# A change to a kernel

A Trainium2 kernel in raw Bass. Each change is traced through the code before it is run; then its result is given, and at the end why.

## The inputs

The reference program's inputs, by name, type and shape:

~~~text
x: float32 [128, 32, 256]
itok_B_1_198: int32 [128]
itok_Bx257_0_4111: int32 [128, 257]
itok_B_37_3939: int32 [128]
L0_cond_weights: float32 [200, 32, 32]
L1_cond_Wq: float32 [256, 256]
L1_cond_Wk: float32 [128, 256]
L1_cond_Wv: float32 [128, 256]
L1_cond_Wo: float32 [256, 256]
L1_cond_q_norm_scale: float32 [32]
L1_cond_k_norm_scale: float32 [32]
L1_cond_k_blocks: float32 [4112, 4, 16, 32]
L1_cond_v_blocks: float32 [4112, 4, 16, 32]
~~~

## The kernel

This version passes the check below. Parts that the changes do not touch are left out, as marked.

~~~python
import numpy as np
import concourse.bass as bass
from concourse import mybir
from contextlib import ExitStack
F32 = mybir.dt.float32
I32 = mybir.dt.int32
ALU = mybir.AluOpType
ACT = mybir.ActivationFunctionType
AX = mybir.AxisListType
P = 128
B, T, D = 128, 32, 256
H, G, HD = 8, 4, 32
H2 = H // G
HALF = HD // 2
BLOCK, WINDOW = 16, 128
NBLK = 257
CACHE = 16 * NBLK
CONDS = 200
EPS = 1e-6
THETA = 10000.0
SCALE = 256.0 ** (-0.5)
BW = G * BLOCK * HD
TOK = G * HD
TPS = P // T
NT = B // TPS
NG = NT // 2
SLOTS = 11
PADDED = 16
BACK = WINDOW // BLOCK
WR = 3
KEYS = SLOTS * BLOCK
CH = KEYS // 2
NW = WR * B
SPREAD = (0, 2, 1)
ORDER = (2, 0, 1)
SKIP = 65536.0
BIG = float(2.0 ** 100)
HUGE = 3.0e38
TWO_PI_A, TWO_PI_B = 6.28125, 0.0019350051879882812
TWO_PI_C = float(2 * np.pi - TWO_PI_A - TWO_PI_B)
ROUND = float(1.5 * 2 ** 23)
PI_IN = 3.1415925
def constants():
# ... lines 44 to 46 left out
    row = lambda a: np.tile(np.asarray(a, np.float64).reshape(1, -1), (P, 1))
    parts = {
        "ident": np.eye(P),
        "ones": np.ones((P, P)),
        "same_quadrant": (p[:, None] // T == p[None, :] // T),
        "token_of_seq": (p[:, None] % TPS == p[None, :] // T),
        "seq_of_slot": (p[:, None] % (2 * TPS) == row(np.arange(8))[:1] % 2 * TPS + row(np.arange(8))[:1] // 2),
        "in_group": (p[:, None] // 8 == np.arange(NG)[None, :]),
        "in_tile": (p[:, None] // TPS == np.arange(NT)[None, :]),
        "eye_t": (p[:, None] % T == np.arange(HD)[None, :]),
        "t": (p % T)[:, None],
# ... lines 58 to 67 left out
    at, n = {}, 0
    for name, a in parts.items():
        at[name] = (n, a.shape[1])
        n += a.shape[1]
    return np.concatenate([a.astype(np.float32) for a in parts.values()], axis=1), at
def build(nc, at, x, cond, table, kv_lens, l0_w, wq, wk, wv, wo, q_scale, k_scale, k_blocks, v_blocks, consts, out):
    with ExitStack() as ctx:
        def sb(name, cols, dt=F32):
            return ctx.enter_context(nc.sbuf_tensor(name, [P, cols], dt))
        def sem(name):
            return ctx.enter_context(nc.semaphore(name))
        l0_rows = nc.dram_tensor("l0_rows", (B, T * HD), F32, kind="Internal").ap()
        new_kv = nc.dram_tensor("new_kv", (B * T, 2 * TOK), F32, kind="Internal").ap()
        upd = [nc.dram_tensor(n, (NW, BW), F32, kind="Internal").ap() for n in ("updated_k", "updated_v")]
        X = sb("x_res", NT * D)
        Q = sb("q_rows", NT * D)
        CST = sb("consts", consts.shape[1])
        WO_T = sb("wo_t", H2 * D)
        WQ_T = sb("wq_t", 2 * D)[:, :]
        RSTD_Q = sb("rstd_q", NT * H)
        ROWS = sb("rows", NW + B)[:, :]
        small = sb("small", 520)
        ints = sb("ints", 120, I32)
        ARENA = sb("arena", 31744)
        def c(name, a=0, b=None):
            s, n = at[name]
            return CST[:, s + a:s + (n if b is None else b)]
# ... lines 95 to 97 left out
        def cut(n):
            s = used[0]
            used[0] += n
            return small[:, s:s + n]
# ... lines 102 to 111 left out
        def icut(n):
            s = n_cols[0]
            n_cols[0] += n
            return ints[:, s:s + n]
# ... lines 116 to 118 left out
        def region(s, n):
            return ARENA[:, s:s + n]
        BASE = [[region(4096 * j + 2048 * kv, BW) for kv in range(2)] for j in range(WR)]
        W_RAW = region(8192, 1536).rearrange("p (o d) -> p o d", d=D)
        TBL_I = ARENA[:, 9728:9728 + NBLK].bitcast(I32)
        TBL = region(9728 + NBLK, NBLK)
        ANG = [region(10242 + 512 * i, NT * HALF) for i in range(3)]
        R0 = 12288
        MERGE = [region(R0 + 4096 * j, BLOCK * 2 * TOK) for j in range(WR)]
        ROW = region(R0, NT * 2 * TOK).rearrange("p (j c) -> p j c", c=2 * TOK)
        A1 = R0 + 8192
        L0_W = region(A1, NT * HD).rearrange("p (j d) -> p j d", d=HD)
        W_DIAG = [region(A1 + 1024 + P * i, P) for i in range(8)]
        W_DIAG4 = [region(A1 + 1024 + 512 * i, 512).rearrange("p (j s d) -> p j s d", j=4, s=TPS) for i in range(2)]
        W_KV = region(A1 + 2048, 2 * D).rearrange("p (c n) -> p c n", c=2)
        X1S = [region(A1 + 2560 + D * i, D) for i in range(2)]
        X1T = [region(A1 + 3072 + D * i, D) for i in range(2)]
        SQ, TA, TB = (region(24576 + 1024 * i, 1024) for i in range(3))
        DIAG = SQ[:, 0:512]
        JUNK = [region(25600 + 2 * B * i, 2 * B) for i in range(8)]
        TABS = [region(27648 + 1024 * i, NT * HD).rearrange("p (j d) -> p j d", d=HD) for i in range(4)]
        COS_Q, SIN_Q, COS_K, SIN_K = TABS
        SS_K, SD_K = RSTD_Q[:, 0:NT * G], RSTD_Q[:, NT * G:2 * NT * G]
        def spare(at_, n):
            return Q[:, T * HD + at_:T * HD + at_ + n]
        MATCHES = spare(0, SLOTS * NW)
        CAND = spare(0, BLOCK * 2 * B).rearrange("p (o j b) -> p o j b", j=2, b=B)
        COVERS = spare(4224, BLOCK * B).rearrange("p (o b) -> p o b", b=B)
        EQ = spare(4224, WR * NW)
        SAME = [region(25600 + NW * i, NW) for i in range(2)]
        SAME_W = [region(25600 + NW * (2 + i), NW) for i in range(2)]
        LHS = [region(29696 + P * i, P) for i in range(2)]
        CODE = spare(4224 + 2048, WR * B)
        XQS = sb("xq_now", D)[:, :]
        XQT = [sb(f"xq_turned{i}", D)[:, :] for i in range(2)]
        KG = [region(8192, BW), region(20480, BW)]
        VG = [region(10240, BW), region(22528, BW)]
        KT = [region(12288, BW), region(4096, BW)]
        VT = [region(14336, BW), region(6144, BW)]
        PR = [region(H * KEYS * i, H * KEYS).rearrange("p (h k) -> p h k", k=KEYS) for i in range(2)]
        PT = [region(16384 + 2048 * i, 2048) for i in range(2)]
        QD = [region(24576 + 1024 * i, 1024).rearrange("p (h n) -> p h n", n=P) for i in range(2)]
        VR = [region(26624 + 1024 * i, 1024) for i in range(2)]
        AT = [region(28672 + D * i, D) for i in range(2)]
        R32 = [region(29184 + D * i, D) for i in range(2)]
        Y = [region(29696 + D * i, D) for i in range(2)]
        QS = [region(30208 + D * i, D) for i in range(2)]
        RB = region(30720, D)
        MASK = [region(30976 + KEYS * i, KEYS) for i in range(2)]
        LOWER = region(31328, KEYS)
        NMAX = [region(31504 + H * i, H) for i in range(2)]
        SUMS = [region(31520 + H * i, H) for i in range(2)]
        PS = [ctx.enter_context(nc.psum_tensor(f"bank{i}", [P, 512], F32)) for i in range(8)]
        S_BANK = ((0, 1, 2, 0), (1, 2, 0, 1))
        S_AGO = ((2, 2, 5, 3), (3, 3, 3, 3))
        O_PS, R_PS, Y_PS = PS[6][:, 0:D], PS[7][:, 0:D], PS[7][:, D:2 * D]
        consts_in, ints_in, w_in, wo_in, gain_in, l0_got, l0_kept, l0_first_in, l0_in = (sem(n) for n in (
            "consts_in", "ints_in", "w_in", "wo_in", "gain_in", "l0_got", "l0_kept", "l0_first_in", "l0_in"))
        x_first_in, x_in, cond_in = sem("x_first_in"), sem("x_in"), sem("cond_in")
        dve_step = sem("dve_step")
        spread_rhs, spread_ps, diag_set, rows_ps, rows_set = (sem(n) for n in (
            "spread_rhs", "spread_ps", "diag_set", "rows_ps", "rows_set"))
        win_set, base_set, lhs_set, idx_ps, idx_set = (sem(n) for n in (
            "win_set", "base_set", "lhs_set", "idx_ps", "idx_set"))
        turned, kept_w, angles, sines, cosines, gains, tables_q, tables_k = (sem(n) for n in (
            "turned", "kept_w", "angles", "sines", "cosines", "gains", "tables_q", "tables_k"))
        l0_w_set, w_diag_set, l0_done, x1s_set, x1_kept, x1_turned, x1t_set, kv_done, kv_kept = (sem(n) for n in (
            "l0_w_set", "w_diag_set", "l0_done", "x1s_set", "x1_kept", "x1_turned", "x1t_set", "kv_done", "kv_kept"))
        k_squared, k_summed, k_root, k_inverted, k_scaled_pool, k_scaled, kv_stored = (sem(n) for n in (
            "k_squared", "k_summed", "k_root", "k_inverted", "k_scaled_pool", "k_scaled", "kv_stored"))
        xq_set, xq_turned, xqt_set, q_done, q_kept = (sem(n) for n in (
            "xq_set", "xq_turned", "xqt_set", "q_done", "q_kept"))
        base_in = [sem(f"base_in{j}") for j in range(WR)]
        won_in = [sem(f"won_in{j}") for j in range(WR)]
        laid_k, laid_v, merged_k, merged_v = (sem(n) for n in (
            "laid_k", "laid_v", "merged_k", "merged_v"))
        laid_first, merged_last = sem("laid_first"), sem("merged_last")
        upd_k_stored, upd_v_stored = ([sem(f"upd_{kv}_stored{j}") for j in range(WR)] for kv in "kv")
        q_squared, q_summed, q_root, q_rstd = (sem(n) for n in ("q_squared", "q_summed", "q_root", "q_rstd"))
        k_in = [sem(f"k_in{i}") for i in range(2)]
        v_in = [sem(f"v_in{i}") for i in range(2)]
        kt_set, vt_set, q_scaled, qd_set, mask_set = (sem(n) for n in (
            "kt_set", "vt_set", "q_scaled", "qd_set", "mask_set"))
        scored, masked, probs, p_turned, p_kept, v_turned, v_kept = (sem(n) for n in (
            "scored", "masked", "probs", "p_turned", "p_kept", "v_turned", "v_kept"))
        inverted, r_set, r_spread, r_kept, summed_o, o_scaled, y_done, y_set = (sem(n) for n in (
            "inverted", "r_set", "r_spread", "r_kept", "summed_o", "o_scaled", "y_done", "y_set"))
        y_sent = [sem(f"y_sent{i}") for i in range(2)]
        KEY_CHUNKS = ((0, 8), (8, 16), (16, 24), (24, 28), (28, NT))
        KC = len(KEY_CHUNKS)
        ROOTS = [slice(G * KEY_CHUNKS[a][0], G * KEY_CHUNKS[b - 1][1]) for a, b in ((0, 2), (2, KC - 1), (KC - 1, KC))]
        QC, QN = 8, NT // 8
        def table_parts(cos_tab, sin_tab, g0):
            sin, cos = (a.rearrange("p (j f) -> p j f", f=HALF) for a in (ANG[1], ANG[2]))
            return [(tab[:, :, HALF * half:HALF * (half + 1)], trig,
                     qk_gain[:, g0 + g:g0 + g + HALF].unsqueeze(1).to_broadcast([P, NT, HALF]))
                    for tab, half, trig, g in ((cos_tab, 0, cos, 0), (cos_tab, 1, cos, HALF),
                                               (sin_tab, 0, sin, HD + HALF), (sin_tab, 1, sin, 0))]
        def lay(copy, merge, base, kv, done, *more):
            copy(merge.rearrange("p (o c) -> p o c", o=BLOCK)[:, :, TOK * kv:TOK * (kv + 1)]
                 .rearrange("p o (g d) -> p g o d", g=G),
                 base[kv].rearrange("p (g o d) -> p g o d", g=G, o=BLOCK), *more).then_inc(done, 1)
        def lay_back(copy, base, merge, kv, done, *more):
            copy(base[kv].rearrange("p (g o d) -> p g o d", g=G, o=BLOCK),
                 merge.rearrange("p (o c) -> p o c", o=BLOCK)[:, :, TOK * kv:TOK * (kv + 1)]
                 .rearrange("p o (g d) -> p g o d", g=G), *more).then_inc(done, 1)
        def keys_of_chunk(n):
            a, b = KEY_CHUNKS[n]
            return ROW[:, a:b, 0:TOK]
        def chunk_flat(buf, n):
            a, b = KEY_CHUNKS[n]
            return buf[:, 0:(b - a) * TOK].rearrange("p (j c) -> p j c", c=TOK)
        def chunk_of(buf, n):
            a, b = KEY_CHUNKS[n]
            return buf[:, 0:(b - a) * TOK].rearrange("p (j g d) -> p j g d", g=G, d=HD)
        def scale_keys(engine, n, done):
            a, b = KEY_CHUNKS[n]
            k4 = keys_of_chunk(n).rearrange("p j (g d) -> p j g d", d=HD)
            engine.tensor_tensor(k4, k4, SD_K[:, G * a:G * b].rearrange("p (j g) -> p j g", g=G)
                                 .unsqueeze(3).to_broadcast([P, b - a, G, HD]), ALU.mult).then_inc(done, 1)
        block = ctx.enter_context(nc.Block())
        @block.sync
        def _(sp):
# ... lines 242 to 249 left out
            sp.dma_start(l0_rows, Q[:, 0:T * HD]).then_inc(l0_kept, 16)
            x_tiles = x.rearrange("(j s) c t -> (s c) j t", s=TPS)
            def load_x(n):
                sp.dma_start(x3[:, 8 * n:8 * n + 8, :], x_tiles[:, 8 * n:8 * n + 8, :]).then_inc(x_in if n else x_first_in, 16)
            load_x(0)
            sp.wait_ge(l0_kept, 16)
            l0_tiles = l0_rows.rearrange("(j s) (c d) -> (s c) j d", s=TPS, d=HD)
            sp.dma_start(L0_W[:, 0:8, :], l0_tiles[:, 0:8, :]).then_inc(l0_first_in, 16)
            sp.dma_start(L0_W[:, 8:NT, :], l0_tiles[:, 8:NT, :]).then_inc(l0_in, 16)
            sp.dma_start(qk_gain[:, 0:HD], q_scale.rearrange("(o d) -> o d", o=1).to_broadcast([P, HD])).then_inc(gain_in, 16)
            sp.dma_start(qk_gain[:, 2 * HD:3 * HD], k_scale.rearrange("(o d) -> o d", o=1).to_broadcast([P, HD])).then_inc(gain_in, 16)
            for o in range(2):
                for e in range(H2):
# ... lines 263 to 267 left out
            def store_new(n, c0, c1):
                a, b = KEY_CHUNKS[n]
                sp.dma_start(new_rows[:, a:b, c0:c1], ROW[:, a:b, c0:c1]).then_inc(kv_stored, 16)
            def store_values(n):
                sp.wait_ge(kv_kept, KEY_CHUNKS[n][1])
                store_new(n, TOK, 2 * TOK)
# ... lines 274 to 282 left out
            for i, j in enumerate(ORDER):
# ... lines 284 to 292 left out
                sp.dma_start(upd[1][P * j:P * (j + 1), :], BASE[j][1]).then_inc(upd_v_stored[j], 16)
            out_tiles = out.rearrange("(j s) c t -> j (s c) t", s=TPS)
            with sp.Fori(0, NG) as g:
                for b2 in range(2):
# ... lines 297 to 302 left out
        def _(pool):
# ... lines 304 to 309 left out
            def add_eye(n):
                if n == 1:
                    pool.wait_ge(l0_in, 16)
                pool.tensor_tensor(L0_W[:, 8 * n:8 * n + 8, :], L0_W[:, 8 * n:8 * n + 8, :],
                                   c("eye_t").unsqueeze(1).to_broadcast([P, 8, HD]), ALU.add).then_inc(l0_w_set, 1)
                pool.wait_ge(l0_w_set, n + 1)
            def w_diag(q):
                if q >= 2:
                    pool.wait_ge(l0_done, 4 * (q - 1))
                wide = [P, 4, TPS, HD]
                pool.tensor_tensor(W_DIAG4[q % 2], L0_W[:, 4 * q:4 * q + 4, :].unsqueeze(2).to_broadcast(wide),
                                   c("same_quadrant").rearrange("p (s d) -> p s d", s=TPS).unsqueeze(1).to_broadcast(wide),
                                   ALU.mult).then_inc(w_diag_set, 1)
            def table_q(n):
                pool.tensor_tensor(*table_parts(COS_Q, SIN_Q, 0)[n], ALU.mult).then_inc(tables_q, 1)
            def key_squares(n):
                k = keys_of_chunk(n)
                pool.wait_ge(kv_kept, KEY_CHUNKS[n][1])
                if n:
                    pool.wait_ge(k_summed, n)
                pool.tensor_tensor(chunk_flat(SQ, n), k, k, ALU.mult).then_inc(k_squared, 1)
            def get_base(j):
                for kv, cache in enumerate((k_blocks, v_blocks)):
                    pool.indirect_dma_start(BASE[j][kv], None, cache.rearrange("n g o d -> n (g o d)"),
                                            bass.IndirectOffsetOnAxis(base_idx[:, j:j + 1], 0),
                                            bounds_check=CACHE - 1, oob_is_err=False).then_inc(base_in[j], 16)
# ... lines 336 to 360 left out
            def gather_cache(g, buf, got, cache):
                pool.indirect_dma_start(buf[g % 2], None, cache.rearrange("n g o d -> n (g o d)"),
                                        bass.IndirectOffsetOnAxis(idx_cache[:, g:g + 1], 0),
                                        bounds_check=CACHE - 1, oob_is_err=False).then_inc(got[g % 2], 16)
            keys, values = (KG, k_in, k_blocks, upd[0]), (VG, v_in, v_blocks, upd[1])
            pool.wait_ge(win_set, 1)
            pool.wait_ge(kv_stored, 16 * 2 * KC)
            for i, j in enumerate(ORDER):
                if i:
                    pool.wait_ge(laid_k, i)
                    pool.wait_ge(laid_v, i)
                else:
                    pool.wait_ge(laid_first, 2)
                for o in range(BLOCK):
                    pool.indirect_dma_start(MERGE[j][:, 2 * TOK * o:2 * TOK * (o + 1)], None, new_kv,
                                            bass.IndirectOffsetOnAxis(win_idx[:, BLOCK * j + o:BLOCK * j + o + 1], 0),
                                            bounds_check=B * T - 1, oob_is_err=False).then_inc(won_in[j], 16)
                if i >= 1:
                    if i == 1:
                        pool.wait_ge(idx_set, 2)
                        pool.wait_ge(upd_k_stored[ORDER[0]], 16)
                        pool.wait_ge(upd_v_stored[ORDER[0]], 16)
                    gather_cache(i - 1, *keys[:3])
                    gather_cache(i - 1, *values[:3])
            def gather_new(g, buf, got, new):
                pool.wait_ge(got[g % 2], 32 * (g // 2) + 16)
                pool.indirect_dma_start(buf[g % 2], None, new,
                                        bass.IndirectOffsetOnAxis(idx_upd[:, g:g + 1], 0),
                                        bounds_check=NW - 1, oob_is_err=False).then_inc(got[g % 2], 16)
            def scale_q(n):
                pool.tensor_tensor(QS[n % 2].rearrange("p (h d) -> p h d", d=HD),
                                   q3[:, n, :].rearrange("p (h d) -> p h d", d=HD),
                                   RSTD_Q[:, H * n:H * (n + 1)].unsqueeze(2).to_broadcast([P, H, HD]),
                                   ALU.mult).then_inc(q_scaled, 1)
            pool.wait_ge(q_rstd, QC)
            scale_q(0)
            scale_q(1)
            for g in range(2):
                for what, stored in ((keys, upd_k_stored), (values, upd_v_stored)):
                    if g == 0:
                        for j in range(WR):
                            pool.wait_ge(stored[j], 16)
                    gather_new(g, what[0], what[1], what[3])
            def asked(n):
                return n // 2 + 2, (keys, values)[n % 2]
            for n in range(NT - 2):
                if n >= 2:
                    g, (buf, got, cache, new) = asked(n - 2)
                    if g < NG:
                        gather_new(g, buf, got, new)
                g, (buf, got, cache, new) = asked(n)
                if g < NG:
                    if n % 2 == 0:
                        pool.wait_ge(kt_set, n + 2)
                    else:
                        pool.wait_ge(vt_set, n + 1)
                    gather_cache(g, buf, got, cache)
                pool.wait_ge(qd_set, n + 1)
                scale_q(n + 2)
        @block.vector
        def _(dve):
            steps = [0]
            def link(ins):
                steps[0] += 1
                ins.then_inc(dve_step, 1)
                dve.wait_ge(dve_step, steps[0])
            dve.wait_ge(ints_in, 32)
            link(dve.tensor_scalar(a_i, kv_i, 4, None, ALU.arith_shift_right))
            dve.tensor_copy(kv_f, kv_i).then_inc(dve_step, 1)
            dve.tensor_copy(TBL, TBL_I).then_inc(dve_step, 1)
            steps[0] += 2
            link(dve.tensor_copy(a_f, a_i))
            dve.wait_ge(consts_in, 16)
            dve.tensor_scalar(by_tile[:, 0:NT], c("in_tile"), kv_f, None, ALU.mult).then_inc(spread_rhs, 1)
            dve.tensor_scalar(by_tile[:, NT:2 * NT], c("in_tile"), a_f, None, ALU.mult).then_inc(spread_rhs, 1)
            link(dve.scalar_tensor_tensor(r_f, a_f, -float(BLOCK), kv_f, ALU.mult, ALU.add))
            link(dve.tensor_scalar(slot_no, c("slot"), a_f, -float(BACK), ALU.add, ALU.add))
            link(dve.tensor_scalar(slot_no, slot_no, 0.0, float(NBLK - 1), ALU.max, ALU.min))
            link(dve.memset(blk, SKIP))
            for s in range(SLOTS):
                dve.scalar_tensor_tensor(MATCHES[:, NBLK * s:NBLK * (s + 1)], c("column"), slot_no[:, s:s + 1], TBL,
                                         ALU.is_equal, ALU.mult, accum_out=blk[:, s:s + 1]).then_inc(dve_step, 1)
            steps[0] += SLOTS
            dve.wait_ge(dve_step, steps[0])
            for j in range(WR):
                dve.tensor_scalar(DIAG[:, B * j:B * (j + 1)], c("ident"), blk[:, BACK + SPREAD[j]:BACK + SPREAD[j] + 1], None,
                                  ALU.mult).then_inc(diag_set, 1)
            dve.tensor_scalar(DIAG[:, NW:NW + B], c("ident"), r_f, None, ALU.mult).then_inc(diag_set, 1)
            dve.tensor_copy(base_idx, blk[:, BACK:BACK + WR]).then_inc(base_set, 1)
            dve.wait_ge(spread_ps, 1)
            link(dve.tensor_scalar(pos, PS[6][:, 0:NT], c("t"), None, ALU.add))
            link(dve.scalar_tensor_tensor(hi, PS[6][:, NT:2 * NT], -float(BLOCK), pos, ALU.mult, ALU.add))
# ... lines 453 to 457 left out
            grid = lambda a: a.rearrange("p (j f) -> p j f", f=HALF)
            link(dve.tensor_tensor(grid(a0), pos.unsqueeze(2).to_broadcast([P, NT, HALF]),
                                   c("inv_freq").unsqueeze(1).to_broadcast([P, NT, HALF]), ALU.mult))
            link(dve.tensor_scalar(a1, a0, float(1 / (2 * np.pi)), ROUND, ALU.mult, ALU.add))
            link(dve.tensor_scalar(a1, a1, ROUND, None, ALU.subtract))
# ... lines 463 to 479 left out
            codes = [CODE[:, B * j:B * (j + 1)] for j in range(WR)]
            dve.tensor_tensor(COVERS, c("off").unsqueeze(2).to_broadcast(per_off),
                              r_row.unsqueeze(1).to_broadcast(per_off), ALU.is_ge).then_inc(dve_step, 1)
            steps[0] += 1
            link(dve.tensor_tensor(codes[0], c("first_code"), r_row, ALU.subtract))
# ... lines 485 to 487 left out
            dve.wait_ge(dve_step, steps[0])
            dve.tensor_tensor(CAND[:, :, 0, :], COVERS, codes[0].unsqueeze(1).to_broadcast(per_off), ALU.mult).then_inc(dve_step, 1)
            steps[0] += 1
            link(dve.scalar_tensor_tensor(CAND[:, :, 1, :], COVERS, 0.0, codes[2].unsqueeze(1).to_broadcast(per_off),
                                          ALU.is_equal, ALU.mult))
            for j in range(WR):
# ... lines 494 to 498 left out
            def last_writer(n, same, codes_, to):
                if n >= len(JUNK):
                    dve.wait_ge(dve_step, first + n - len(JUNK) + 1)
                dve.tensor_tensor_reduce(out=JUNK[n % len(JUNK)][:, 0:codes_.shape[-1]], in0=same, in1=codes_, scale=1.0,
                                         scalar=0.0, op0=ALU.mult, op1=ALU.max, accum_out=to).then_inc(dve_step, 1)
# ... lines 504 to 511 left out
            won3 = won.rearrange("p (j o) -> p j o", o=BLOCK)
            link(dve.tensor_tensor(won3, won3, won_whole.unsqueeze(2).to_broadcast([P, WR, BLOCK]), ALU.max))
            nobody = JUNK[0][:, 0:WR * BLOCK]
            link(dve.tensor_scalar(nobody, won, 0.0, SKIP, ALU.is_equal, ALU.mult))
            link(dve.tensor_tensor(won3, won3, c("off").unsqueeze(1).to_broadcast([P, WR, BLOCK]), ALU.add))
            dve.scalar_tensor_tensor(win_idx, won, -float(BLOCK + 1), nobody, ALU.add, ALU.add).then_inc(win_set, 1)
            dve.wait_ge(win_set, 1)
            def invert_roots(n):
                dve.wait_ge(k_root, n + 1)
                dve.reciprocal(SD_K[:, ROOTS[n]], SD_K[:, ROOTS[n]]).then_inc(k_inverted, 1)
            for n, (a, b) in enumerate(KEY_CHUNKS):
# ... lines 523 to 526 left out
                dve.wait_ge(kv_kept, b)
                dve.tensor_tensor(ta, k4, COS_K[:, a:b, :].unsqueeze(2).to_broadcast([P, b - a, G, HD]),
                                  ALU.mult).then_inc(dve_step, 1)
                for half in range(2):
                    dve.tensor_tensor(tb[:, :, :, HALF * half:HALF * (half + 1)],
                                      k4[:, :, :, HALF * (1 - half):HALF * (2 - half)],
                                      SIN_K[:, a:b, HALF * half:HALF * (half + 1)].unsqueeze(2)
                                      .to_broadcast([P, b - a, G, HALF]), ALU.mult).then_inc(dve_step, 1)
                steps[0] += 3
                dve.wait_ge(k_squared, n + 1)
                dve.tensor_reduce(SS_K[:, G * a:G * b], SQ[:, 0:(b - a) * TOK].rearrange("p (h d) -> p h d", d=HD), AX.X,
                                  ALU.add).then_inc(k_summed, 1)
                dve.wait_ge(dve_step, steps[0])
                link(dve.tensor_tensor(k4, ta, tb, ALU.add))
            invert_roots(1)
            dve.wait_ge(k_inverted, 2)
            for n in range(2, KC - 1):
                scale_keys(dve, n, k_scaled)
            invert_roots(2)
            dve.wait_ge(k_inverted, 3)
            scale_keys(dve, KC - 1, k_scaled)
            for s in range(SLOTS):
                same = SAME[s % 2]
                link(dve.tensor_scalar(same, ROWS[:, 0:NW], blk[:, s:s + 1], None, ALU.is_equal))
                dve.tensor_tensor_reduce(out=SAME_W[s % 2], in0=same, in1=c("writer"), scale=1.0, scalar=0.0,
                                         op0=ALU.mult, op1=ALU.max, accum_out=match[:, s:s + 1]).then_inc(dve_step, 1)
                steps[0] += 1
            dve.wait_ge(dve_step, steps[0])
            link(dve.tensor_scalar(miss, match, 0.0, SKIP, ALU.is_gt, ALU.mult))
            link(dve.tensor_tensor(blk[:, 0:SLOTS], blk[:, 0:SLOTS], miss, ALU.add))
            lhs = [a.rearrange("p (s k) -> p s k", k=PADDED) for a in LHS]
            place = c("seq_of_slot").unsqueeze(2).to_broadcast([P, 8, PADDED])
            link(dve.tensor_tensor(lhs[0], blk.unsqueeze(1).to_broadcast([P, 8, PADDED]), place, ALU.mult))
            link(dve.tensor_scalar(miss, match, 0.0, SKIP, ALU.is_equal, ALU.mult))
            link(dve.scalar_tensor_tensor(blk[:, 0:SLOTS], match, -1.0, miss, ALU.add, ALU.add))
            dve.tensor_tensor(lhs[1], blk.unsqueeze(1).to_broadcast([P, 8, PADDED]), place, ALU.mult).then_inc(lhs_set, 1)
            unit = dve.alloc_register("units_scored")
            dve.reg_mov(unit, 0)
            def spread_q(n, b2):
                dve.wait_ge(q_scaled, n + 1)
                for rg in range(TPS):
                    ins = dve.transpose(QD[b2][T * rg:T * (rg + 1), :, T * rg:T * (rg + 1)],
                                        QS[b2][T * rg:T * (rg + 1), :].rearrange("p (h d) -> p h d", d=HD))
                ins.then_inc(qd_set, 1)
            def mask_lower(n):
                dve.tensor_scalar(LOWER, c("neg_dist"), lo[:, bass.ds(n, 1)], 0.0, ALU.add, ALU.max).then_inc(mask_set, 1)
            def mask(n, b2):
                dve.wait_ge(mask_set, 2 * n + 1)
                dve.scalar_tensor_tensor(MASK[b2], c("dist"), hi[:, bass.ds(n, 1)], LOWER, ALU.subtract, ALU.max).then_inc(mask_set, 1)
            base = steps[0]
            def rotate_q(n):
                tiles = bass.ds(QN * n, QN)
                qt = q3[:, tiles, :].rearrange("p j (h d) -> p j h d", d=HD)
                ta, tb = (a.rearrange("p (j h d) -> p j h d", j=QN, h=H) for a in (TA, TB))
                wide = [P, QN, H, HD]
                dve.wait_ge(q_squared, n + 1)
                dve.tensor_reduce(ss, SQ.rearrange("p (h d) -> p h d", d=HD), AX.X, ALU.add).then_inc(q_summed, 1)
                dve.tensor_tensor(ta, qt, COS_Q[:, tiles, :].unsqueeze(2).to_broadcast(wide), ALU.mult).then_inc(dve_step, 1)
                for half in range(2):
                    dve.tensor_tensor(tb[:, :, :, HALF * half:HALF * (half + 1)],
                                      qt[:, :, :, HALF * (1 - half):HALF * (2 - half)],
                                      SIN_Q[:, tiles, HALF * half:HALF * (half + 1)].unsqueeze(2).to_broadcast([P, QN, H, HALF]),
                                      ALU.mult).then_inc(dve_step, 1)
                dve.wait_ge(dve_step, base + 4 * n + 3)
                dve.tensor_tensor(qt, ta, tb, ALU.add).then_inc(dve_step, 1)
                dve.wait_ge(q_root, n + 1)
                dve.reciprocal(RSTD_Q[:, bass.ds(QN * H * n, QN * H)], sd).then_inc(q_rstd, 1)
                dve.wait_ge(dve_step, base + 4 * n + 4)
            dve.wait_ge(tables_q, 4)
            dve.wait_ge(kv_stored, 16 * 2 * KC)
            for j in ORDER[1:]:
                dve.wait_ge(base_in[j], 32)
                lay(dve.tensor_copy, MERGE[j], BASE[j], 1, laid_v)
            def merge_v(j):
                dve.wait_ge(won_in[j], 16 * BLOCK)
                lay_back(dve.tensor_copy, BASE[j], MERGE[j], 1, merged_v)
            for (a, b), j in zip(((0, 2), (2, 5), (5, QC)), ORDER):
                with dve.Fori(a, b) as n:
                    rotate_q(n)
                if a == 0:
                    dve.wait_ge(idx_ps, 1)
                    dve.tensor_copy(idx_cache, PS[6][:, 0:NG]).then_inc(idx_set, 1)
                    dve.tensor_copy(idx_upd, PS[6][:, NG:2 * NG]).then_inc(idx_set, 1)
                if b < QC:
                    merge_v(j)
                else:
                    steps[0] = base + 4 * QC
                    for b2 in range(2):
                        link(dve.memset(QD[b2], 0.0))
                    mask_lower(0)
                    mask(0, 0)
                    spread_q(0, 0)
            def turn(buf, turned, got, done, g, p, half):
                dve.wait_ge(got[p], 16 * (g - p) + 32)
                cols = slice(BW // 2 * half, BW // 2 * (half + 1))
                dve.transpose(turned[p][:, cols].rearrange("p (g k o) -> p g o k", g=G // 2, o=BLOCK),
                              buf[p][:, cols].rearrange("p (g o d) -> p g o d", g=G // 2, d=HD)).then_inc(done, 1)
            def lower(n, b2, g):
                dve.wait_ge(mask_set, 2 * n + 2)
                dve.reg_add(unit, unit, 1)
                dve.wait_ge(merged_v, WR - 1)
                dve.wait_ge(scored, unit)
                for h2 in range(H2):
                    h = H2 * g + h2
                    dve.tensor_tensor_reduce(out=PR[b2][:, h, :], in0=PS[S_BANK[b2][g]][:, KEYS * h2:KEYS * (h2 + 1)],
                                             in1=MASK[b2], scale=1.0, scalar=HUGE, op0=ALU.add, op1=ALU.min,
                                             accum_out=NMAX[b2][:, h:h + 1]).then_inc(masked, 1)
            def invert(n, b2):
                dve.wait_ge(probs, 8 * n + 8)
                dve.reciprocal(SUMS[b2], SUMS[b2]).then_inc(inverted, 1)
            def repeat_r(n, b2):
                dve.wait_ge(inverted, n + 1)
                dve.tensor_copy(R32[b2].rearrange("p (e g d) -> p e g d", e=H2, g=G),
                                SUMS[b2].rearrange("p (g e) -> p e g", e=H2).unsqueeze(3)
                                .to_broadcast([P, H2, G, HD])).then_inc(r_set, 1)
            def scale_o(n, b2):
                dve.wait_ge(summed_o, n + 1)
                dve.wait_ge(r_kept, n + 1)
                dve.tensor_tensor(AT[b2], O_PS, RB, ALU.mult).then_inc(o_scaled, 1)
            def add_res(n, b2, sent):
                dve.wait_ge(y_done, n + 1)
                if sent is not None:
                    dve.wait_ge(y_sent[b2], sent)
                dve.tensor_tensor(Y[b2], Y_PS, X[:, bass.ds(D * n, D)], ALU.add).then_inc(y_set, 1)
            def stage(n, m, i):
                b2, p, loop = m % 2, m // 2 % 2, not isinstance(n, int)
                new, prev, old = loop or n < NT, loop or 1 <= n <= NT, loop or 2 <= n < NT + 2
                g = 2 * i + p
                more = loop or (new and (b2 == 0 or g + 1 < NG))
                if new:
                    lower(n, b2, 0)
                if loop or n >= 3:
                    sent = 16 * (g - 2 if b2 == 0 else g - 1)
                    add_res(n - 3, 1 - b2, sent if loop or n >= 5 else None)
                if loop or n + 1 < NT:
                    mask_lower(n + 1)
                    spread_q(n + 1, 1 - b2)
                if new:
                    lower(n, b2, 1)
                if prev:
                    invert(n - 1, 1 - b2)
                if loop or n + 1 < NT:
                    mask(n + 1, 1 - b2)
                if prev:
                    repeat_r(n - 1, 1 - b2)
                turn_args = ((VG, VT, v_in, vt_set, g, p), (KG, KT, k_in, kt_set, g + 1, 1 - p))[b2]
                if more:
                    turn(*turn_args, 0)
                if new:
                    lower(n, b2, 2)
                if old:
                    scale_o(n - 2, b2)
                if new:
                    lower(n, b2, 3)
                if more:
                    turn(*turn_args, 1)
            for half in range(2):
                turn(KG, KT, k_in, kt_set, 0, 0, half)
            for n in range(4):
                stage(n, n, 0)
            with dve.Fori(1, NT // 4 - 1) as i:
                for m in range(4):
                    stage(4 * i + m, m, i)
            for n in range(NT - 4, NT + 3):
                stage(n, n % 4, n // 4)
        @block.scalar
        def _(act):
            act.wait_ge(rows_ps, 1)
            act.activation(ROWS, PS[7][:, :], ACT.Copy).then_inc(rows_set, 1)
            for half in range(2):
# ... lines 697 to 702 left out
            def stage_x1(j, slot):
                act.wait_ge(l0_done, j + 1)
                act.activation(X1S[slot], PS[slot][:, 0:D], ACT.Copy).then_inc(x1s_set, 1)
            def keep_x1(j, slot):
                act.activation(X[:, bass.ds(D * j, D)], PS[slot][:, 0:D], ACT.Copy).then_inc(x1_kept, 1)
            def turned_x1(j, slot):
                act.wait_ge(x1_turned, j + 1)
                act.activation(X1T[slot], PS[2 + slot][:, 0:D], ACT.Copy).then_inc(x1t_set, 1)
            def keep_kv(j, slot):
                act.wait_ge(kv_done, j + 1)
                act.activation(ROW[:, bass.ds(j, 1), :].rearrange("p o c -> p (o c)"), PS[4 + slot][:, 0:D],
                               ACT.Copy).then_inc(kv_kept, 1)
            def root_keys(n, summed):
                act.wait_ge(k_summed, summed)
                act.activation(SD_K[:, ROOTS[n]], SS_K[:, ROOTS[n]], ACT.Sqrt, bias=c("eps"), scale=1.0 / HD).then_inc(k_root, 1)
            def tiles8(k):
                for u in range(8):
                    j, slot = 8 * k + u, u % 2
                    static = isinstance(k, int)
                    if static and j == ROOT_AT:
                        root_keys(0, 2)
                    turned_x1(j, slot)
                    if not static or j + 1 < NT:
                        stage_x1(j + 1, 1 - slot)
                        keep_x1(j + 1, 1 - slot)
                    if not static or j:
                        keep_kv(j - 1, 1 - slot)
            ROOT_AT = NT - 3
# ... lines 731 to 748 left out
            def stage_xq(j):
                act.activation(XQS, X[:, bass.ds(D * j, D)], ACT.Copy).then_inc(xq_set, 1)
            def turned_xq(j, slot):
                act.wait_ge(xq_turned, j + 1)
                act.activation(XQT[slot], PS[2 + slot][:, 0:D], ACT.Copy).then_inc(xqt_set, 1)
            def keep_q(j, slot):
                act.wait_ge(q_done, j + 1)
                act.activation(Q[:, bass.ds(D * j, D)], PS[4 + slot][:, 0:D], ACT.Copy).then_inc(q_kept, 1)
            def root_q(n):
                act.wait_ge(q_summed, n + 1)
                act.activation(sd, ss, ACT.Sqrt, bias=c("eps"), scale=1.0 / HD).then_inc(q_root, 1)
            def chunk_q(n):
                static = isinstance(n, int)
                for u in range(QN):
                    j, slot = QN * n + u, u % 2
                    turned_xq(j, slot)
                    if not static or j + 1 < NT:
                        stage_xq(j + 1)
                    if not static or j:
                        keep_q(j - 1, 1 - slot)
                    if u == 0 and (not static or n):
                        square_q(n - 1)
            def square_q(n):
                if not isinstance(n, int) or n:
                    root_q(n - 1)
                act.wait_ge(q_kept, QN * n + QN)
                act.activation(SQ, Q[:, bass.ds(QN * D * n, QN * D)], ACT.Square).then_inc(q_squared, 1)
            def merge_k(j):
                act.wait_ge(won_in[j], 16 * BLOCK)
                lay_back(act.activation, BASE[j], MERGE[j], 0, merged_k, ACT.Copy)
# ... lines 779 to 804 left out
            def exps(n, b2, g):
                for h2 in range(H2):
                    h = H2 * g + h2
                    act.wait_ge(masked, 8 * n + h + 1)
                    act.activation(PR[b2][:, h, :], PR[b2][:, h, :], ACT.Exp, bias=NMAX[b2][:, h:h + 1], scale=-1.0,
                                   accum_out=SUMS[b2][:, h:h + 1]).then_inc(probs, 1)
            def keep_p(n, b2, g):
                act.wait_ge(p_turned, 4 * n + g + 1)
                act.activation(PT[b2][0:CH, 512 * g:512 * (g + 1)], PS[3 + g % 2][0:CH, :], ACT.Copy).then_inc(p_kept, 1)
            def keep_v(n, b2, ch):
                act.wait_ge(v_turned, 2 * n + ch + 1)
                act.activation(VR[b2][0:CH, 512 * ch:512 * (ch + 1)], PS[5][0:CH, :], ACT.Copy).then_inc(v_kept, 1)
            def keep_r(n):
                act.wait_ge(r_spread, n + 1)
                act.activation(RB, R_PS, ACT.Copy).then_inc(r_kept, 1)
            def stage(n, m):
                b2, loop = m % 2, not isinstance(n, int)
                new, prev, old = loop or n < NT, loop or 1 <= n <= NT, loop or 2 <= n < NT + 2
                for g in range(G):
                    if new and g < 3:
# ... lines 825 to 827 left out
                    if prev and g in (1, 3):
                        keep_v(n - 1, 1 - b2, int(g == 3))
                    if prev:
                        keep_p(n - 1, 1 - b2, g)
# ... lines 832 to 841 left out
        def _(pe):
# ... lines 843 to 853 left out
            def layer0(k, u):
                if isinstance(k, int) and 8 * k + u == 8:
                    pe.wait_ge(x_in, 48)
                if u % 4 == 0:
                    pe.wait_ge(w_diag_set, 2 * k + u // 4 + 1)
                pe.matmul(PS[u % 2][:, 0:D], W_DIAG[u % 8], X[:, bass.ds(D * (8 * k + u), D)], start=True, stop=True).then_inc(l0_done, 1)
            def project_kv(slot):
                for half in range(2):
                    ins = pe.matmul(PS[4 + slot][:, 0:D], X1T[slot][:, P * half:P * (half + 1)], W_KV[:, half, :],
                                    start=(half == 0), stop=(half == 1))
                ins.then_inc(kv_done, 1)
            def tiles8(k):
                for u in range(8):
                    j, slot = 8 * k + u, u % 2
                    pe.wait_ge(x1s_set, j + 1)
                    for half in range(2):
                        ins = pe.transpose(PS[2 + slot][:, P * half:P * (half + 1)], X1S[slot][:, P * half:P * (half + 1)], ident)
                    ins.then_inc(x1_turned, 1)
                    if not isinstance(k, int) or j + 1 < NT:
                        layer0(k, u + 1)
                    if not isinstance(k, int) or j:
                        project_kv(1 - slot)
            pe.wait_ge(kept_w, 4)
# ... lines 877 to 891 left out
            def turn_xq(j, slot):
                pe.wait_ge(xq_set, j + 1)
                for half in range(2):
                    ins = pe.transpose(PS[2 + slot][:, P * half:P * (half + 1)], XQS[:, P * half:P * (half + 1)], ident)
                ins.then_inc(xq_turned, 1)
            def project_q(slot):
                for half in range(2):
                    ins = pe.matmul(PS[4 + slot][:, 0:D], XQT[slot][:, P * half:P * (half + 1)],
                                    WQ_T[:, D * half:D * (half + 1)], start=(half == 0), stop=(half == 1))
                ins.then_inc(q_done, 1)
# ... lines 902 to 916 left out
            def keys_of(buf, g, b2):
                return buf[:, 512 * g + 256 * b2:512 * g + 256 * b2 + KEYS]
            def score(n, b2, p, g):
                ago = S_AGO[b2][g]
                if not isinstance(n, int) or 4 * n + g >= ago:
                    pe.wait_ge(masked, 8 * n + 2 * (g - ago + 1))
                for h2 in range(H2):
                    ins = pe.matmul(PS[S_BANK[b2][g]][:, KEYS * h2:KEYS * (h2 + 1)], QD[b2][:, H2 * g + h2, :],
                                    keys_of(KT[p], g, b2), start=True, stop=True)
                ins.then_inc(scored, 1)
            def turn_v(n, b2, p, ch):
                if not isinstance(n, int) or 2 * n + ch >= 1:
                    pe.wait_ge(v_kept, 2 * n + ch)
                for g in range(G):
                    ins = pe.transpose(PS[5][0:CH, P * g:P * (g + 1)],
                                       keys_of(VT[p], g, b2)[:, CH * ch:CH * (ch + 1)], ident)
                ins.then_inc(v_turned, 1)
            def turn_p(n, b2, g):
                if not isinstance(n, int) or 4 * n + g >= 2:
                    pe.wait_ge(p_kept, 4 * n + g - 1)
                pe.wait_ge(probs, 8 * n + 2 * g + 2)
                for ch in range(2):
                    for h2 in range(H2):
                        at_ = P * (H2 * ch + h2)
                        ins = pe.transpose(PS[3 + g % 2][0:CH, at_:at_ + P],
                                           PR[b2][:, H2 * g + h2, CH * ch:CH * (ch + 1)], ident)
                ins.then_inc(p_turned, 1)
            def attend(n, b2):
                if not isinstance(n, int) or n >= 1:
                    pe.wait_ge(o_scaled, n)
                pe.wait_ge(p_kept, 4 * n + 4)
                pe.wait_ge(v_kept, 2 * n + 2)
                o_ps = O_PS.rearrange("p (e t) -> p e t", e=H2)
                for rg in range(TPS):
                    for ch in range(2):
                        for g in range(G):
                            ins = pe.matmul(
                                o_ps[HD * g:HD * (g + 1), :, T * rg:T * (rg + 1)],
                                VR[b2][0:CH, 512 * ch + P * g + HD * rg:512 * ch + P * g + HD * (rg + 1)],
                                PT[b2][0:CH, 512 * g + 256 * ch:512 * g + 256 * (ch + 1)]
                                .rearrange("p (e t) -> p e t", e=H2)[:, :, T * rg:T * (rg + 1)],
                                start=(ch == 0), stop=(ch == 1), tile_position=(0, HD * g), skip_group_check=True)
                ins.then_inc(summed_o, 1)
            def spread_r(n, b2):
                pe.wait_ge(r_set, n + 1)
                if not isinstance(n, int) or n >= 1:
                    pe.wait_ge(y_set, n)
                for e in range(H2):
                    ins = pe.transpose(R_PS[:, P * e:P * (e + 1)], R32[b2][:, P * e:P * (e + 1)], ident)
                ins.then_inc(r_spread, 1)
            def project_o(n, b2):
                pe.wait_ge(o_scaled, n + 1)
                for e in range(H2):
                    ins = pe.matmul(Y_PS, AT[b2][:, P * e:P * (e + 1)], WO_T[:, D * e:D * (e + 1)],
                                    start=(e == 0), stop=(e == H2 - 1))
                ins.then_inc(y_done, 1)
            def stage(n, m):
                b2, p, p_prev = m % 2, m // 2 % 2, (m - 1) // 2 % 2
                loop = not isinstance(n, int)
                new, prev, old = loop or n < NT, loop or 1 <= n <= NT, loop or 2 <= n < NT + 2
                if new:
                    if b2 == 0:
                        pe.wait_ge(kt_set, n + 1)
                    pe.wait_ge(qd_set, n + 1)
                    score(n, b2, p, 0)
                for g in range(G):
# ... lines 983 to 985 left out
                    if prev and g in (1, 3):
                        if b2 == 1 and g == 1:
                            pe.wait_ge(vt_set, n + 1)
                        turn_v(n - 1, 1 - b2, p_prev, int(g == 3))
                    if prev:
                        turn_p(n - 1, 1 - b2, g)
# ... lines 992 to 1004 left out
def kernel(x, itok_B_1_198, itok_Bx257_0_4111, itok_B_37_3939, L0_cond_weights, L1_cond_Wq, L1_cond_Wk, L1_cond_Wv,
# ... lines 1006 to 1009 left out
    table, at = constants()
    ins = {
        "x": x, "cond": itok_B_1_198, "table": itok_Bx257_0_4111, "kv_lens": itok_B_37_3939, "l0_w": L0_cond_weights,
        "wq": L1_cond_Wq, "wk": L1_cond_Wk, "wv": L1_cond_Wv, "wo": L1_cond_Wo,
        "q_scale": L1_cond_q_norm_scale, "k_scale": L1_cond_k_norm_scale,
        "k_blocks": L1_cond_k_blocks, "v_blocks": L1_cond_v_blocks, "consts": table,
    }
    arrays = {f"in_{n}": np.ascontiguousarray(a) for n, a in ins.items()}
    aps = {n: nc.dram_tensor(f"in_{n}", a.shape, mybir.dt.from_np(a.dtype), kind="ExternalInput").ap()
           for n, a in ((k[3:], v) for k, v in arrays.items())}
    out = nc.dram_tensor("out", (B, T, D), F32, kind="ExternalOutput").ap()
    build(nc, at, out=out, **aps)
    return run_bass_kernel_spmd(nc, [arrays], core_ids=[0]).results[0]["out"]
~~~

## The check

Each version is built for the chip and then run in the instruction-level simulator with its race detector on. The run must end, and the outputs must be finite and agree with the reference within bounds. A version can fail by a data race, a semaphore race, a deadlock, NaN or inf, wrong values, a read of memory that it has not written, or a refusal by the build. The simulator fills memory that was never written with NaN and refuses most reads of bytes that still belong to an earlier tile.

## Change 1, to the kernel above

~~~diff
--- before.py
+++ after.py
@@ -164,6 +164,7 @@
         Y = [region(29696 + D * i, D) for i in range(2)]
         QS = [region(30208 + D * i, D) for i in range(2)]
         RB = region(30720, D)
+        QT = XQT
         MASK = [region(30976 + KEYS * i, KEYS) for i in range(2)]
         LOWER = region(31328, KEYS)
         NMAX = [region(31504 + H * i, H) for i in range(2)]
@@ -199,6 +200,7 @@
         v_in = [sem(f"v_in{i}") for i in range(2)]
         kt_set, vt_set, q_scaled, qd_set, mask_set = (sem(n) for n in (
             "kt_set", "vt_set", "q_scaled", "qd_set", "mask_set"))
+        qt_set, qd_zero = sem("qt_set"), sem("qd_zero")
         scored, masked, probs, p_turned, p_kept, v_turned, v_kept = (sem(n) for n in (
             "scored", "masked", "probs", "p_turned", "p_kept", "v_turned", "v_kept"))
         inverted, r_set, r_spread, r_kept, summed_o, o_scaled, y_done, y_set = (sem(n) for n in (
@@ -392,9 +394,19 @@
                                    q3[:, n, :].rearrange("p (h d) -> p h d", d=HD),
                                    RSTD_Q[:, H * n:H * (n + 1)].unsqueeze(2).to_broadcast([P, H, HD]),
                                    ALU.mult).then_inc(q_scaled, 1)
+            def spread_q(n):
+                pool.wait_ge(qt_set, n + 1)
+                if n >= 2:
+                    pool.wait_ge(scored, 4 * (n - 1))
+                for rg in range(TPS):
+                    ins = pool.tensor_copy(QD[n % 2][T * rg:T * (rg + 1), :, T * rg:T * (rg + 1)],
+                                           QT[n % 2][T * rg:T * (rg + 1), :].rearrange("p (h t) -> p h t", t=T))
+                ins.then_inc(qd_set, 1)
             pool.wait_ge(q_rstd, QC)
             scale_q(0)
             scale_q(1)
+            pool.wait_ge(qd_zero, 2)
+            spread_q(0)
             for g in range(2):
                 for what, stored in ((keys, upd_k_stored), (values, upd_v_stored)):
                     if g == 0:
@@ -403,7 +415,11 @@
                     gather_new(g, what[0], what[1], what[3])
             def asked(n):
                 return n // 2 + 2, (keys, values)[n % 2]
-            for n in range(NT - 2):
+            for n in range(NT - 1):
+                spread_q(n + 1)
+                if n >= NT - 2:
+                    continue
+                scale_q(n + 2)
                 if n >= 2:
                     g, (buf, got, cache, new) = asked(n - 2)
                     if g < NG:
@@ -415,8 +431,6 @@
                     else:
                         pool.wait_ge(vt_set, n + 1)
                     gather_cache(g, buf, got, cache)
-                pool.wait_ge(qd_set, n + 1)
-                scale_q(n + 2)
         @block.vector
         def _(dve):
             steps = [0]
@@ -562,12 +576,11 @@
             dve.tensor_tensor(lhs[1], blk.unsqueeze(1).to_broadcast([P, 8, PADDED]), place, ALU.mult).then_inc(lhs_set, 1)
             unit = dve.alloc_register("units_scored")
             dve.reg_mov(unit, 0)
-            def spread_q(n, b2):
+            def turn_q(n, b2):
                 dve.wait_ge(q_scaled, n + 1)
-                for rg in range(TPS):
-                    ins = dve.transpose(QD[b2][T * rg:T * (rg + 1), :, T * rg:T * (rg + 1)],
-                                        QS[b2][T * rg:T * (rg + 1), :].rearrange("p (h d) -> p h d", d=HD))
-                ins.then_inc(qd_set, 1)
+                if not isinstance(n, int) or n >= 2:
+                    dve.wait_ge(qd_set, n - 1)
+                dve.transpose(QT[b2], QS[b2]).then_inc(qt_set, 1)
             def mask_lower(n):
                 dve.tensor_scalar(LOWER, c("neg_dist"), lo[:, bass.ds(n, 1)], 0.0, ALU.add, ALU.max).then_inc(mask_set, 1)
             def mask(n, b2):
@@ -612,10 +625,10 @@
                 else:
                     steps[0] = base + 4 * QC
                     for b2 in range(2):
-                        link(dve.memset(QD[b2], 0.0))
+                        dve.memset(QD[b2], 0.0).then_inc(qd_zero, 1)
                     mask_lower(0)
                     mask(0, 0)
-                    spread_q(0, 0)
+                    turn_q(0, 0)
             def turn(buf, turned, got, done, g, p, half):
                 dve.wait_ge(got[p], 16 * (g - p) + 32)
                 cols = slice(BW // 2 * half, BW // 2 * (half + 1))
@@ -660,7 +673,7 @@
                     add_res(n - 3, 1 - b2, sent if loop or n >= 5 else None)
                 if loop or n + 1 < NT:
                     mask_lower(n + 1)
-                    spread_q(n + 1, 1 - b2)
+                    turn_q(n + 1, 1 - b2)
                 if new:
                     lower(n, b2, 1)
                 if prev:
~~~

### Trace

1. The diff, hunk by hunk.
- `QT = XQT`: a second name for two existing [128,256] fp32 tensors. It allocates nothing.
- New semaphores `qt_set` and `qd_zero`.
- Pool gains `spread_q(n)`: four copies QT[n%2] to QD[n%2], waits on `qt_set` and `scored`, one increment of `qd_set`. Before the gathers it adds a wait on `qd_zero` and `spread_q(0)`.
- The Pool loop runs n = 0..30. `spread_q(n + 1)` and `scale_q(n + 2)` come ahead of the gathers, and the old `qd_set` wait goes.
- DVE `spread_q` becomes `turn_q`: one transpose QS[b2] to QT[b2], incrementing `qt_set`, with a wait on `qd_set` from n = 2.
- The two QD memsets lose `link` and increment `qd_zero`. The calls are renamed in the prologue and in `stage`.

2. Does the split produce the same QD? B = 128 and T = 32 give TPS = 4 and NT = 32. By the Trainium skill's VectorE page, the DVE transposes independent 32×32 blocks. Block (rg, h) of the [128,256] transpose gives QT[32rg+d, 32h+t] = QS[32rg+t, 32h+d]. The Pool copy places this at QD[32rg+d, h, 32rg+t], which is the position the old [32,8,32] transpose filled. Each copy has 32 partitions and 8×32 elements on both sides, all in SBUF, so Pool may run it. Both tensors are fp32. The values match.

3. Is XQT free when `turn_q(0, 0)` writes it? ACT writes XQT in `turned_xq` and PE reads it in `project_q`. The turn comes after `rotate_q(7)`, which waits `q_squared` ≥ 8. ACT's `square_q(7)` waits `q_kept` ≥ 4·7+4 = 32, and each `keep_q(j)` waits `q_done` ≥ j+1. All 32 projections have therefore read XQT. XQT[1], written later in DVE order, is covered as well. No printed attention line uses XQT otherwise.

4. Are QD's zeros safe without `link`? QD[0] is SQ (24576..25599) and QD[1] is TA (25600..26623).
- The last SQ read is the reduce in `rotate_q(7)`. Its `q_summed` leads to ACT's root and to the wait `q_root` ≥ 8.
- The last TA read is the add, closed by the wait `dve_step` ≥ base+4·7+4.
- Pool waits `qd_zero` ≥ 2, reachable only after both memsets, before the first copy. PE waits `qd_set`, which Pool raises after that wait. Off-diagonal zeros of both buffers are ordered before PE's reads.
- The removed waits guarded no other neighbour: `mask_lower(0)` writes LOWER, not QD, and no later `link` uses the count.

5. Can scaling overwrite QS too early? `scale_q(n + 2)` writes QS[n%2], last read by `turn_q(n)`. The preceding `spread_q(n + 1)` waits `qt_set` ≥ n+2, so `turn_q(n)` and `turn_q(n+1)` are complete.
- At n = 0: `qt_set` ≥ 2, then `scale_q(2)` fills QS[0].
- At n = 14: `qt_set` ≥ 16, then `scale_q(16)`.
- At n = 29: `qt_set` ≥ 31, then `scale_q(31)`.
Iteration 30 only spreads unit 31. All 32 units are scaled and spread once.

6. Can the DVE overwrite QT before Pool has read it? `turn_q(n)` replaces unit n−2's tile and waits `qd_set` ≥ n−1, the count after `spread_q(n-2)`. For n = 2 this is 1, for n = 16 it is 15, for n = 31 it is 30. In the Fori the argument is an expression, so the wait is always emitted. Units 0 and 1 replace no earlier unit's tile.

7. Only the fourth Pool copy increments `qd_set`. Could core 0 still be writing the first? The Trainium skill's GPSIMD page warns that consecutive Pool instructions do not synchronise cores. It also says completion requires all eight, and that idle cores send a dummy request. Each core takes the broadcast instructions in turn, so finishing the fourth follows its share of the earlier ones. The page does not spell out the completion of an earlier unsignalled write, so this is a small reservation. The four copies touch disjoint quadrants, and none reads another's output. QT comes from the DVE behind `qt_set`, so the stale cross-core read the page warns of does not arise.

8. Can Pool overwrite QD while PE scores? Unit n replaces unit n−2. `scored` rises once per group, so after unit n−2 it is 4(n−1), exactly the wait. For n = 2 it is 4, for n = 16 it is 60, for n = 31 it is 120. The increment sits on the second matmul, and matmuls complete in program order.

9. Was the old DVE increment ordering PE against other DVE work? PE waits `qd_set` ≥ n+1. Pool supplies it only after `qt_set` ≥ n+1, raised at the same place in the DVE stream. Those earlier DVE orderings survive transitively. Only Pool increments `qd_set`, only DVE `qt_set` and `qd_zero`, and only PE `scored`. Every count is monotone, so no wait is met by rival increments.

10. Is there a cycle at the start? Pool needs `q_rstd` = 8, then scales units 0 and 1. DVE clears QD, needs only `q_scaled` ≥ 1 for the first turn and raises `qt_set` to 1. Pool spreads unit 0 before its new-cache gathers. Nothing in that turn needs those gathers. DVE then turns K for group 0, which makes `kt_set` 2. PE scores, `lower(0,0,0)` finishes, `turn_q(1)` raises `qt_set` to 2, and Pool enters iteration 0.

11. Do gathers placed after the spread block the steady state?
- K group 2 is turned in DVE stage 3. Its gather_new is in Pool iteration 2, after `spread_q(3)`. That needs `turn_q(3)` from DVE stage 2 and `scored` ≥ 8, both earlier.
- V group 2 is turned in stage 4. Its gather_new is in iteration 3, after `spread_q(4)`, which needs stage 3's turn and `scored` ≥ 12.
- Iteration 2's cache wait is `kt_set` ≥ 4, supplied by stage 1. Iteration 3's is `vt_set` ≥ 4, supplied by stage 2.
- At iteration 16, `spread_q(17)` needs `turn_q(17)` from stage 16 and `scored` ≥ 64 after unit 15. K group 9, turned in stage 17, is then gathered.
- At the end, iterations 28 and 29 collect K and V group 15. The skipped iteration 30 would ask for group 16, which `g < NG` already excluded.
`turn_q(n+1)` needs `q_scaled` ≥ n+2, produced in Pool iteration n−1 before its gathers. Every edge points to earlier work.

12. Omitted parts of the constants and `kernel` do not decide these edges. Two semaphores add little, and SBUF does not grow. The riskiest new access is Pool's write of QD against PE's reads, closed by `pool.wait_ge(scored, 4 * (n - 1))`. Next is the reuse of XQT, closed by the `q_kept` ≥ 32 chain. No fault was found, and the forecast is a pass.

Verdict before the run: it passes the check (chance of passing: 91 in 100).

### Result

The version failed with a data race.

~~~text
RaceCondition: Serialization hazard (Pool instruction with Q7 core 2 reading SBUF partitions 32-47 then Pool instruction with Q7 core 0 reading SBUF partitions 32-47): the earlier instruction completes at semaphore $175 >= 16 and engine Pool has only waited for $175 >= 0 when the current instruction issues; two Q7 cores both reading, or both writing, the same 16 SBUF partitions at the same time can corrupt data and hang the Pool engine (seen on trn2 hardware). Make the Pool engine wait for the earlier instruction's completion before it issues the current one.
Earlier instruction:
I-368 :  PL DMACopy out=[dt.float32@arena_set+20480:[[31744, 128], [1, 2048]]] in=[dt.float32@in_k_blocks_set:[[2048, 4112], [1, 2048]], dt.int32@ints_set+55:[[120, 128], [1, 1]], R[Pool_val_4111_366]] queue=qPoolDynamic mode=Copy oob_is_err=False cce_op=AluOpType.bypass single_packet=False ant_dge_precooked=False  update:S[k_in1]+=16
Current instruction:
I-378 :  PL TensorCopy out=[dt.float32@arena_set+1040416:[[31744, 32], [128, 8], [1, 32]]] in=[dt.float32@xq_turned0_set+8192:[[256, 32], [1, 256]]] 
~~~

## Trying a fix

The earlier instruction, I-368, is `gather_cache(1, *keys[:3])`. Its output is `KG[1]` and it completes on `k_in1`, $175. Q7 core 2 reads its offsets on partitions 32-47. The current I-378 is the `rg` = 1 copy of `spread_q(0)`: 8192 = 32·256, and 1040416 = 32·31744 + 24576 + 32. Cores are counted from its start partition, so core 0 reads those partitions. `qd_zero` and `qt_set` do not cover that gather. The sliced `pool.tensor_copy` caused it; `scale_q(1)` and the gathers before later spreads carry the same risk. The repair can keep each core on its own partitions. Waiting for every gather would be an alternative, but one full-partition product with `same_quadrant`, as in `w_diag`, cures all the slices at once.

~~~diff
--- before.py
+++ after.py
@@ -399,8 +399,9 @@
                 if n >= 2:
                     pool.wait_ge(scored, 4 * (n - 1))
-                for rg in range(TPS):
-                    ins = pool.tensor_copy(QD[n % 2][T * rg:T * (rg + 1), :, T * rg:T * (rg + 1)],
-                                           QT[n % 2][T * rg:T * (rg + 1), :].rearrange("p (h t) -> p h t", t=T))
-                ins.then_inc(qd_set, 1)
+                wide = [P, H, TPS, T]
+                pool.tensor_tensor(QD[n % 2].rearrange("p h (s t) -> p h s t", s=TPS),
+                                   QT[n % 2].rearrange("p (h t) -> p h t", t=T).unsqueeze(2).to_broadcast(wide),
+                                   c("same_quadrant").rearrange("p (s t) -> p s t", s=TPS).unsqueeze(1).to_broadcast(wide),
+                                   ALU.mult).then_inc(qd_set, 1)
             pool.wait_ge(q_rstd, QC)
             scale_q(0)
~~~

Core k now serves partitions 16k to 16k+15 in the spread, as in `scale_q` and the gathers, so no second core touches them. The mask keeps the diagonal blocks and writes zeros elsewhere. Those extra writes are ordered by `qd_zero` at first and by `scored` later. The counts and the space stay the same. The new risks are the four-dimensional broadcast, which mirrors `w_diag`, and a hidden race in the reused `XQT` or the moved gathers. A pass is likely. Chance of passing: 87 in 100.

The patched version passed the check.

The run confirms that the cross-core hazard is gone in the simulator and that no other fault shows; the patched version was not run on a chip. The patch cures the fault and keeps the spread on Pool. The try named a wait for every gather as an alternative; that wait alone would leave the unawaited `scale_q` products next to the sliced copies, so waits would have to order those two against each other as well. It gives up compact copying: the product writes 1024 elements per partition where the four copies wrote 256. It also rewrites every zero, so the two `dve.memset(QD[b2], 0.0)` and `qd_zero` look needless.

## Why change 1 failed

The deciding rule is that a Pool compute instruction counts its Q7 cores from the start partition of its operand. The Trainium skill's GPSIMD page adds that consecutive Pool instructions are no barrier between cores. Before the change the quadrant slices were DVE transposes, and the printed Pool compute operands spanned all 128 partitions, which protected these lines.

A chip would be at risk too: the hazard is real on trn2, where it can corrupt data or hang Pool.

The trace in hindsight. Step 7 asked whether the four copies conflict with one another and answered "The four copies touch disjoint quadrants, and none reads another's output". That holds, but it looked at data and at the four copies alone. It did not work out which core serves partitions 32-63 in a copy that starts there, nor compare this with the full-width neighbours.

The printed code shows those neighbours: the gathers, whose semaphores Pool itself awaits only in `gather_new`, and `scale_q`. In the loop `scale_q(n + 2)` directly follows the narrow copies with no wait on them, so it likely meets the same hazard, though no run reported that pair.

Step 2's "so Pool may run it" checked shape and memory only. Step 12 named the write of `QD` against PE's reads as the riskiest access, and so missed the core overlap inside Pool. Steps 6 and 8, on the reuse of `QT` and `QD`, hold, and the patched version still rests on them.

To carry over. When quadrant-sliced work moves to Pool, map each operand's 16-partition groups to Q7 cores from its start partition, and compare with neighbouring Pool instructions, gathers' index reads included. Where different cores both read, or both write, the same 16 partitions and no wait already orders the two instructions, put a completion wait between them, or widen the operand to all 128 partitions so that each core keeps its own.
